# A change to a kernel

A Trainium2 kernel in raw Bass. Each change is traced through the code before it is run; then its result is given, and at the end why.

## The inputs

From the reference program:

~~~python
kernel_name = 'mk_hybrid_d1_jaxref_r8_18f616'
~~~

The reference program's inputs, by name, type and shape:

~~~text
L0_attn_a_x: float32 [16, 256, 128]
L0_attn_a_c_attn_w: float32 [384, 128]
L0_attn_a_c_attn_b: float32 [384]
L0_attn_a_q2l_w: float32 [32, 8]
L0_attn_a_q2l_b: float32 [32]
L0_attn_a_kv2l_w: float32 [32, 8]
L0_attn_a_kv2l_b: float32 [32]
L0_attn_a_l2o_w: float32 [8, 32]
L0_attn_a_l2o_b: float32 [8]
L0_attn_a_wqk_w: float32 [32, 32]
L0_attn_a_wqk_b: float32 [32]
L0_attn_a_cproj_w: float32 [128, 128]
L0_attn_a_cproj_b: float32 [128]
L0_attn_b_Wq: float32 [128, 128]
L0_attn_b_bq: float32 [128]
L0_attn_b_Wk: float32 [128, 128]
L0_attn_b_bk: float32 [128]
L0_attn_b_Wv: float32 [128, 128]
L0_attn_b_bv: float32 [128]
L0_attn_b_Wo: float32 [128, 128]
L0_attn_b_bo: float32 [128]
L0_ffn_gate_w: float32 [128, 8]
L0_ffn_gate_b: float32 [8]
L0_ffn_w1: float32 [8, 128, 512]
L0_ffn_b1: float32 [8, 512]
L0_ffn_w2: float32 [8, 512, 128]
L0_ffn_b2: float32 [8, 128]
~~~

## The kernel

This version passes the check below. Parts that the changes do not touch are left out, as marked.

~~~python
from contextlib import ExitStack
import itertools
import numpy as np
import concourse.bass as bass
from concourse import mybir
F32 = mybir.dt.float32
F32R = mybir.dt.float32r
BF16 = mybir.dt.bfloat16
F16 = mybir.dt.float16
I32 = mybir.dt.int32
ALU = mybir.AluOpType
ACT = mybir.ActivationFunctionType
AX = mybir.AxisListType.X
P = 128
B, S, D = 16, 256, 128
T = B * S
NT = T // P
H, HD, L = 16, 8, 32
G = 4
CH = 512
NCH = T // CH
CT = CH // P
UNITS = 8
E, F = 8, 512
FT = F // P
ROWS = 256
RB = ROWS // P
# ... lines 28 to 40 stand in the diff
_at = 0
for _name, _n in (("ident", P), ("cos", S), ("sin", S), ("block_no", BLOCKS), ("token_no", NH), ("prefer", E),
                  ("stack", 2), ("one24", 1),
                  ("head_mask", H), ("group_mask", G), ("rep8", P), ("rep32", P), ("sel", P),
                  ("stack8", P), ("causal", P), ("before", P), ("lane_no", P)):
# ... lines 46 to 79 left out
        self.eng, self.sem, self.base, self.n = eng, sem, 0, 0
# ... lines 81 to 95 left out
    def __init__(self, kind, g, c, bank, by_act=("query", "key", "query2", "out_t", "gate_t")):
        self.kind, self.g, self.c, self.bank = kind, g, c, bank
# ... lines 98 to 104 left out
        s.before = last.get(s.bank)
# ... lines 106 to 134 left out
        self.at = number(self.steps)
# ... lines 136 to 153 left out
class Plan:
    FIRST = [("prep", 0, 7), ("query", 0, 6), ("key", 0, 5), ("query", 1, 7), ("key", 1, 6), ("value", 0, 4)]
    EARLY = [("query", 0), ("key", 0), ("query", 1), ("key", 1), ("query", 2), ("key", 2), ("query", 3), ("key", 3)]
# ... lines 157 to 176 left out
        self.at = number(self.steps)
    def find(self, kind, g, c):
        return self.at[kind, g, c]
def norm_b(c):
    return c + 1 if c < 3 else 2 * c - 2
def gate_norm_b(c):
    return 2 * c + 5 if c < 5 else c + 9
# ... lines 184 to 201 stand in the diff
        return c - 2, gate_norm_b(c - 2), (range(0, 1), range(1, 2), range(2, 4))[u], 1
    return None
# ... lines 204 to 216 stand in the diff
    x_tiles = x.rearrange("b s d -> (b s) d").rearrange("(t p) d -> p t d", p=P)
    out_tiles = out.rearrange("b s d -> (b s) d").rearrange("(t p) d -> p t d", p=P)
    normed = nc.dram_tensor("normed", [T, D], F32, kind="Internal").ap()
    normed_tiles = normed.rearrange("(t p) d -> p t d", p=P)
    rows_out = nc.dram_tensor("expert_rows", [TILES * ROWS, D], F32, kind="Internal").ap()
    with ExitStack() as ctx:
        def sb(name, shape, dt=F32, scope=ctx):
            return scope.enter_context(nc.sbuf_tensor(name, shape, dt))
        def sem(name):
            return ctx.enter_context(nc.semaphore(name))
        X = sb("X", [P, NT, D])
        C = sb("C", [P, KEPT_W])
        ident = C[:, _COLS["ident"][0]:_COLS["ident"][1]]
        def con(name, rows=P):
# ... lines 231 to 236 left out
        W1 = sb("W1", [P, E * F])
# ... lines 238 to 264 left out
        slot_of = sb("slot_of", [P, 2 * NT], I32)
# ... lines 266 to 269 left out
        gap, gap_exp, exp_sum = (sb(name, [P, NT]) for name in ("gap", "gap_exp", "exp_sum"))
# ... lines 271 to 276 left out
        slot_f = sb("slot_f", [P, 2, NT])
        block_i = sb("block_i", [P, 2, NT], I32)
        block_f = sb("block_f", [P, 2, NT], F16)
        lane_f = sb("lane_f", [P, 2, NT], F16)
# ... lines 281 to 287 stand in the diff
        v_aug = sb("v_aug", [P, 2, CT, H, L])
        with ExitStack() as prep:
            C_prep = sb("C_prep", [P, CONST_W - KEPT_W], F32, prep)
            cw = sb("cw", [P, 3, D], F32, prep)
            cp = sb("cp", [P, D], F32, prep)
            wb = sb("wb", [P, 4, D], F32, prep)
            wo_turned = sb("wo_turned", [P, D], F32, prep)
            cp_turned = sb("cp_turned", [P, D], F32, prep)
# ... lines 296 to 314 left out
            bias_part = sb("bias_part", [P, 2], F32, prep)
        first_hot, second_hot = sb("first_hot", [P, NT, E]), sb("second_hot", [P, NT, E])
# ... lines 317 to 325 stand in the diff
            M = sb("M", [P, 2, P], F32, att)
            PT = sb("PT", [P, 2, 2, 3, 2, P], F32, att)
            o_t = sb("o_t", [P, 2, CH], F32, att)
            Y = sb("Y", [P, CT, D], F32, att)
# ... lines 330 to 333 left out
            with ExitStack() as only_a:
# ... lines 335 to 344 left out
            qs = sb("qs", [P, 2, G, 2, S], F32R, att)
            ks = sb("ks", [P, 2, G, 2, S], F32R, att)
# ... lines 347 to 360 stand in the diff
        r_bank, h_bank, y_bank = bank[6:8], (bank[0:2], bank[2:4]), bank[4:6]
        first_loaded = sem("first_loaded")
        weights_loaded = sem("weights_loaded")
        const_loaded = sem("const_loaded")
        x1_loaded = sem("x1_loaded")
        x2_loaded = sem("x2_loaded")
        b1_loaded = sem("b1_loaded")
        x0_loaded = sem("x0_loaded")
        rest_loaded = sem("rest_loaded")
        experts_loaded = sem("experts_loaded")
        constant_ready = sem("constant_ready")
        wo_ready = sem("wo_ready")
        pe_prep = sem("pe_prep")
        dve_prep = sem("dve_prep")
        dve_own = sem("dve_own")
        att_sems = {n: {k: sem(f"{n}_{k}") for k in (
            "w_ready", "freed_act", "freed_dve", "hi_ready", "queries_ready", "keys_ready", "s_ready", "max_ready", "mt_ready",
            "st_ready", "exp_done", "masked", "pv_ready", "o_copied", "ln_ready", "var_ready", "rstd_ready", "root_ready", "biased")} for n in "ab"}
        att_sems["a"].update({k: sem(f"a_{k}") for k in (
            "mt_copied", "queries_swapped", "keys_swapped", "straight_ready", "queries_roped", "keys_roped", "key_hi_ready", "query_hi_ready")})
# ... lines 381 to 389 stand in the diff
        block = ctx.enter_context(nc.Block())
        N_FIRST, N_WEIGHTS, N_REST = 9, 3, 12
        @block.sync
        def _(sp):
# ... lines 394 to 397 left out
            with nc.allow_non_contiguous_dma(reason="small transposed weights"):
                for dst, src in small:
                    sp.dma_start(dst, src).then_inc(first_loaded, 16)
                sp.dma_start(l2o_row[:, :], l2o_b.rearrange("(a o) -> a o", a=1)).then_inc(weights_loaded, 16)
                sp.dma_start(b3[:, :], c_attn_b.rearrange("(s p) -> p s", p=P)).then_inc(weights_loaded, 16)
            for dst, src in ((cp[:, :], cproj_w), (layers["a"]["out_b"][:, :], cproj_b.partition_broadcast(P)),
                             (layers["b"]["out_b"][:, :], bo.partition_broadcast(P)), (layers["b"]["v_bias"][:, :], bv.partition_broadcast(P))):
                sp.dma_start(dst, src).then_inc(rest_loaded, 16)
            sp.dma_start(X[:, CT:2 * CT, :], x_tiles[:, CT:2 * CT, :]).then_inc(x1_loaded, 16)
            sp.dma_start(X[:, 2 * CT:NT, :], x_tiles[:, 2 * CT:NT, :]).then_inc(x2_loaded, 16)
            sp.dma_start(W1[:, :].rearrange("p (e f) -> p e f", e=E), w1.rearrange("e d f -> d e f")).then_inc(experts_loaded, 16)
            sp.dma_start(W2[:, :].rearrange("p (e k d) -> p e k d", e=E, k=FT), w2.rearrange("e (k p) d -> p e k d", p=P)).then_inc(experts_loaded, 16)
            with nc.allow_non_contiguous_dma(reason="biases as columns"):
                sp.dma_start(b1_cols[:, :].rearrange("p (e k) -> p e k", e=E), b1.rearrange("e (k p) -> p e k", p=P)).then_inc(b1_loaded, 16)
            for n, e_ in (("a", "1"), ("b", "2")):
                m, me = att_sems[n], moe_sems[e_]
# ... lines 414 to 425 stand in the diff
                sp.wait_ge(moe_sems["2"]["got_used"], 2 * CT * (c + 1))
                sp.dma_start(out_tiles[:, c * CT:(c + 1) * CT, :], X[:, c * CT:(c + 1) * CT, :]).then_inc(stored, 16)
            sp.wait_ge(stored, 16 * NCH)
        @block.gpsimd
        def _(pool):
            nc.gpsimd.memset(neg_half[:, :], -0.5).then_inc(constant_ready, 1)
            pool.wait_ge(constant_ready, 1)
            def root(m, nth, which=0):
# ... lines 434 to 436 left out
                nc.gpsimd.tensor_tensor(shift[:, which, :], neg_mean[:, which, :], rstd[:, which, :], ALU.mult).then_inc(m["rstd_ready"], 1)
# ... lines 438 to 442 left out
            def add_bias(m, w, c, nth):
                pool.wait_ge(m["ln_ready"], nth)
                xs = X[:, c * CT:(c + 1) * CT, :]
                nc.gpsimd.tensor_tensor(xs, xs, w["out_b"][:, :].unsqueeze(1).broadcast_to([P, CT, D]), ALU.add).then_inc(m["biased"], 1)
            def gather_rows(m, i):
# ... lines 448 to 461 stand in the diff
                turned = [0]
                def start_rope(s):
                    which = 0 if s.kind == "query" else 1
                    pool.wait_ge(m["freed_act"], s.freed)
                    nc.gpsimd.tensor_tensor(two(straight[:, which, :]), two(whole[:, which, :]), con("cos").unsqueeze(1).broadcast_to([P, 2, S]),
                                            ALU.mult).then_inc(m["straight_ready"], 1)
                    turned[0] += 1
                def end_rope(s):
                    which = 0 if s.kind == "query" else 1
                    pool.wait_ge(m["straight_ready"], turned[0])
                    pool.wait_ge(m["keys_swapped" if which else "queries_swapped"], s.stacked)
                    dst = k_w[:, :] if which else q_rope[:, s.g % 2, :]
                    nc.gpsimd.tensor_tensor(dst, straight[:, which, :], swapped[:, which, :],
                                            ALU.add).then_inc(m["keys_roped" if which else "queries_roped"], 1)
                def key_low(i):
                    pool.wait_ge(m["key_hi_ready"], i + 1)
                    nc.gpsimd.tensor_tensor(k_l[:, i % 3, :, :], two(k_w[:, :]), k_h[:, i % 3, :, :].bitcast(F32), ALU.subtract).then_inc(m["keys_ready"], 1)
# ... lines 479 to 484 left out
                for unit in range(NCH * UNITS):
# ... lines 486 to 494 left out
                    if statistics_a(unit) is not None:
                        root(m, normal_a(unit + 1)[1])
                    if u == 7:
# ... lines 498 to 503 stand in the diff
                    pool.wait_ge(m["freed_act"], s.freed)
                    nc.gpsimd.tensor_tensor(ks[:, s.c % 2, s.g, :, :].rearrange("p b s -> p (b s)"), whole[:, 1, :],
                                            minus[:, 1, :].bitcast(F32), ALU.add).then_inc(m["keys_ready"], 1)
# ... lines 507 to 509 left out
                for unit in range(NCH * UNITS):
                    c, u = divmod(unit, UNITS)
# ... lines 512 to 517 left out
                    if gathers_at(unit):
                        gather_results("1", *gathers_at(unit))
                    if root_at(unit):
                        root(m, *root_at(unit))
                    if u == 1:
# ... lines 523 to 551 stand in the diff
                for r in range(4):
                    pool.wait_ge(m[f"stored{r}"], 16 * len(range(r, TILES, 4)))
# ... lines 554 to 572 left out
        def _(dve):
            own = Order(dve, dve_own)
            v = nc.vector
            def tile_statistics(c, tiles, which=0):
                for t in tiles:
                    own.did(v.bn_stats(stats[:, which, t, :], X[:, c * CT + t, :]))
# ... lines 579 to 646 left out
            def weights_b():
# ... lines 648 to 651 left out
                for copy in range(3):
                    cols = slice(copy * HD, (copy + 1) * HD)
# ... lines 654 to 672 left out
            def closing(m, w, s, pairs_first):
# ... lines 674 to 703 left out
                elif s.kind == "out":
                    dve.wait_ge(m["w_ready"], s.made)
                    dve.wait_ge(m["biased"], s.c + 1)
                    xs = X[:, s.c * CT:(s.c + 1) * CT, :].rearrange("p t d -> p (t d)")
# ... lines 708 to 724 left out
            def pair_max(m, unit, pair):
                dve.wait_ge(m["s_ready"], 2 * unit + pair + 1)
                banks, cols = slice(2 - 2 * pair, 4 - 2 * pair), slice((2 - 2 * pair) * L, (4 - 2 * pair) * L, L)
# ... lines 728 to 735 left out
            def choose(part, lo, hi, me):
                n, at, here = hi - lo, slice(lo, hi), slice(lo % NH, lo % NH + hi - lo)
                values, first, hot = (logit[:, at, :], top[0], first_hot) if part < 2 else (rest[:, here, :], top[1], second_hot)
# ... lines 739 to 753 left out
            def weigh(h, me):
                at = slice(h * NH, (h + 1) * NH)
                dve.wait_ge(me["exp_ready"], h + 1)
                own.then(v.tensor_scalar(exp_sum[:, at], gap_exp[:, at], 1.0, None, ALU.add))
                own.then(v.reciprocal(weight[0][:, at], exp_sum[:, at]))
                own.did(v.tensor_tensor(weight[1][:, at], weight[0][:, at], gap_exp[:, at], ALU.mult))
# ... lines 760 to 826 left out
                v.tensor_copy(source[:, 0:blocks], table2[:, 0, 0:blocks]).then_inc(me["slots_ready"], 1)
# ... lines 828 to 834 left out
                v.tensor_copy(source[:, EARLY * RB:], table2[:, 1, EARLY * RB:]).then_inc(me["slots_ready"], 1)
# ... lines 836 to 841 left out
            def late_experts():
                n, at = TILES - EARLY, slice(EARLY, TILES)
                every = tiles_to[0:1, :, :].rearrange("p s e -> p (s e)")
# ... lines 845 to 854 left out
            def route_first(m, w, me, plan, unit):
# ... lines 856 to 865 left out
                elif d == 7:
                    offsets(0)
                elif d == 8:
                    slots(0)
                elif d == 9:
                    slots_of(0)
                elif d == 10:
                    lanes(0)
                elif d in (11, 12):
                    lane_hots(0, d - 11)
                elif d in (13, 14):
# ... lines 877 to 884 stand in the diff
                return dve.value_load(expert_of[0:1, bass.ds(i, 1)], min_val=0, max_val=E - 1)
            def split_rows(m, i):
# ... lines 887 to 911 stand in the diff
                        dve.wait_ge(m["freed_dve"], s.freed)
                        for part in range(4):
                            choose(part, NT - CT, NT, me)
                v.memset(scratch1[:, :], 0.0).then_inc(attended[n], 1)
                dve.wait_ge(attended[n], 1)
            def attention_a():
                m, w, plan = att_sems["a"], layers["a"], PlanA()
                def swap(s):
# ... lines 920 to 923 left out
                    v.tensor_tensor(pair, pair, con("sin").unsqueeze(1).broadcast_to([P, 2, S]),
                                    ALU.mult).then_inc(m["keys_swapped" if which else "queries_swapped"], 1)
                def query_low(i):
                    dve.wait_ge(m["query_hi_ready"], i + 1)
                    v.tensor_tensor(q_l[:, i % 3, :, :].rearrange("p b s -> p (b s)"), q_w[:, :],
                                    q_h[:, i % 3, :, :].rearrange("p b s -> p (b s)").bitcast(F32), ALU.subtract).then_inc(m["queries_ready"], 1)
# ... lines 930 to 966 left out
            def attention_b():
                m, w, plan = att_sems["b"], layers["b"], Plan()
                def join_max(unit):
                    c, u = divmod(unit, UNITS)
                    dve.wait_ge(m["mt_ready"], unit + 1)
                    v.tensor_tensor(q_aug[:, :, :], PS[:, 0:2, 3 * P:4 * P],
                                    qs[:, c % 2, u % G, u // G, :].bitcast(F32).rearrange("p (b q) -> p b q", b=2), ALU.add).then_inc(m["aug_ready"], 1)
# ... lines 974 to 978 left out
                for unit in range(NCH * UNITS):
# ... lines 980 to 983 left out
                    if c and adds_at(unit):
                        chunk, rows = adds_at(unit)
                        add_expert_rows("1", chunk, rows, False)
# ... lines 987 to 991 left out
                        closing(m, w, plan.late[unit], False)
# ... lines 993 to 1002 stand in the diff
                        if adds_at(unit) and rows[0] % 2:
                            dve.wait_ge(moe_sems["1"]["got_used"], chunk * 2 * CT + rows[0] + 1)
                            tile_statistics(chunk, range(rows[0] // 2, rows[0] // 2 + 1))
                        if u == 6:
                            dve.wait_ge(m["freed_dve"], plan.find("out", 0, c - 1).freed)
                            tile_statistics(c - 1, range(CT), 1)
                        if u == 7:
                            end_statistics(m, 1)
                    route_first(m, w, moe_sems["2"], plan, unit)
                close(m, w, plan, "b")
            def experts(n):
                m = moe_sems[n]
                def finish(i):
                    r, e = i % 4, expert(i)
                    if i >= 4:
                        dve.wait_ge(m[f"stored{r}"], 16 * (i // 4))
                    dve.wait_ge(m["down_ready"], i + 1)
                    v.tensor_tensor(y_rows[:, r, :, :], y_bank[r % 2][:, 0:ROWS].rearrange("p (b d) -> p b d", b=RB),
                                    b2_rows[:, bass.ds(e, 1), :].broadcast_to([P, RB, D]), ALU.add).then_inc(m["y_ready"], 1)
                def route_second(i):
                    if i == 0:
                        dve.wait_ge(m["rank_ready"], 1)
                        own.then(v.tensor_copy(rank[:, :, :].rearrange("p t e -> p (t e)"), y_bank[1][:, 0:(NH + 1) * E]))
# ... lines 1026 to 1047 stand in the diff
                    if i == TABLE_AT:
# ... lines 1049 to 1076 stand in the diff
                    v.memset(scratch2[:, :], 0.0)
            attention_a()
# ... lines 1079 to 1081 left out
            for c in range(RESULTS // (2 * CT), NCH):
                add_expert_rows("2", c, range(2 * CT))
        @block.scalar
        def _(act):
            s = nc.scalar
            def normal(n, c, nth, sent, tiles=range(CT), which=0):
                m = att_sems[n]
                act.wait_ge(m["rstd_ready"], nth)
                if sent > 0:
                    act.wait_ge(kept[n][(sent - 1) // 4], 16 * ((sent - 1) % 4 + 1))
# ... lines 1092 to 1104 left out
            def copy_o(m, batch):
                act.wait_ge(m["pv_ready"], (batch + 1) * G)
                s.activation(o_t[:, batch % 2, :], bank[6], ACT.Copy).then_inc(m["o_copied"], 1)
            def gap_exponent(n, h):
                m, at = moe_sems[n], slice(h * NH, (h + 1) * NH)
                act.wait_ge(m["gap_ready"], h + 1)
                s.activation(gap_exp[:, at], gap[:, at], ACT.Exp).then_inc(m["exp_ready"], 1)
            def turned_high(m, i):
                r = i % 4
                act.wait_ge(m["turned"], i + 1)
                if i >= 2:
                    act.wait_ge(m["up_ready"], i - 1)
                s.activation(xg_hi[:, r % 2, :], r_bank[r % 2][:, 0:ROWS], ACT.Copy).then_inc(m["turned_hi"], 1)
            def gelu(m, i):
                r = i % 4
                if i == EARLY:
                    act.wait_ge(m["slots_ready"], 2)
                e = act.value_load(expert_of[0:1, bass.ds(i, 1)], min_val=0, max_val=E - 1)
                act.wait_ge(m["up_ready"], i + 1)
                if i >= 2:
                    act.wait_ge(m["down_ready"], i - 1)
                for k in range(FT):
# ... lines 1127 to 1143 stand in the diff
                def step(st):
                    at = bank[st.bank]
# ... lines 1146 to 1151 left out
                    elif st.kind == "query2":
# ... lines 1153 to 1157 left out
                        s.activation(q_h[:, (st.stacked - 1) % 3, :, :].rearrange("p b s -> p (b s)"), q_w[:, :], ACT.Copy).then_inc(m["query_hi_ready"], 1)
# ... lines 1159 to 1171 left out
                for unit in range(NCH * UNITS):
# ... lines 1173 to 1184 left out
                    if normal_a(unit):
                        chunk, nth, tiles = normal_a(unit)
                        normal("a", chunk, nth, 0 if tiles[0] else c - 1, tiles)
                    if plan.close[unit]:
                        step(plan.close[unit])
# ... lines 1190 to 1195 stand in the diff
                            first_highs(moe_sems["1"])
                        normal("a", st.c, gate_norm_b(st.c), st.c if st.c == NCH - 1 else 0, range(2, 4) if st.c < NCH - 1 else range(CT))
                        if st.c == NCH - 1:
                            gelu(moe_sems["1"], 0)
                    step(st)
            def attention_b():
# ... lines 1202 to 1220 left out
                for unit in range(NCH * UNITS):
# ... lines 1222 to 1230 left out
                    if normal_at(unit):
                        chunk, nth, tiles, which = normal_at(unit)
                        normal("b", chunk, nth, 0 if tiles[0] else c - 1 - which, tiles, which)
# ... lines 1234 to 1239 stand in the diff
                            first_highs(moe_sems["2"])
                        normal("b", st.c, gate_norm_b(st.c), st.c, range(CT), 1)
                        if st.c == NCH - 1:
                            gelu(moe_sems["2"], 0)
                    step(st)
            def experts(n):
                m = moe_sems[n]
                for i in range(TILES):
                    if i + 2 < TILES:
# ... lines 1249 to 1259 stand in the diff
            act.dma_start(X[:, 0:CT, :], x_tiles[:, 0:CT, :]).then_inc(x0_loaded, 16)
            act.dma_start(C_prep[:, :], const[:, KEPT_W:CONST_W]).then_inc(first_loaded, 16)
# ... lines 1262 to 1275 left out
        def _(pe):
            t_ = nc.tensor
# ... lines 1278 to 1306 left out
            def product(o, w_hi, w_lo, x_hi, x_lo, start=True):
                t_.matmul(o, w_hi, x_hi, start=start, stop=False, skip_group_check=True)
                t_.matmul(o, w_lo, x_hi, start=False, stop=False, skip_group_check=True)
                return t_.matmul(o, w_hi, x_lo, start=False, stop=True, skip_group_check=True)
# ... lines 1311 to 1328 left out
            def common(m, w, plan, s, nth, batches, moe):
# ... lines 1330 to 1334 left out
                elif s.kind == "value":
                    pe.wait_ge(m["freed_dve"], plan.find("prep", 0, s.c).freed)
                    for t in range(CT):
                        cols = slice(t * P, (t + 1) * P)
                        ins = product(at[:, cols], x_hi[:, s.c % 2, cols], x_lo[:, s.c % 2, cols], w["v_hi"][:, :], w["v_lo"][:, :])
                elif s.kind in ("query", "key"):
                    pe.wait_ge(m["freed_dve"], plan.find("prep", 0, s.c).freed)
                    cols, which = slice(s.g * P, (s.g + 1) * P), 0 if s.kind == "query" else 1
# ... lines 1343 to 1372 left out
            def turn_max(m, unit):
                pe.wait_ge(m["max_ready"], unit + 1)
                for q in range(2):
                    ins = t_.transpose(bank[q][:, 3 * P:4 * P], M[:, q, :], ident)
                ins.then_inc(m["mt_ready"], 1)
            def weighted(m, unit, g, b_, at):
# ... lines 1379 to 1381 left out
                for kb in range(2):
                    for j in range(G):
                        ins = t_.matmul(bank[6][j * L:(j + 1) * L, at + kb * P:at + S], v_aug[:, unit // UNITS % 2, 2 * b_ + kb, g * G + j, :],
                                        PT[:, unit % 2, j // 2, 1 - kb:3 - 2 * kb, j % 2, :], start=(unit % G == 0 and kb == 0), stop=(g % 2 == 1 and kb == 1),
                                        skip_group_check=True)
# ... lines 1387 to 1407 stand in the diff
                pe.wait_ge(m["slots_ready"], 1)
                for i in range(2):
                    turn_rows(m, i)
                up(m, 0)
            def attention_a():
                m, w, plan = att_sems["a"], layers["a"], PlanA()
                def step(s):
                    bank_free(m, s)
                    if s.kind == "query2":
                        pe.wait_ge(m["queries_roped"], s.stacked)
                        t_.matmul(bank[s.bank], wqk_blk[:, :], q_rope[:, s.g % 2, :], start=True, stop=True).then_inc(m["w_ready"], 1)
                    else:
                        common(m, w, plan, s, norm_b(s.c) if s.kind == "prep" else gate_norm_b(s.c), range(4), moe_sems["1"])
                def phase(unit, pair, next_unit):
                    turned, straight = [(2 * pair + h, 4 + h) for h in range(2)], [(2 - 2 * pair + h, 2 - 2 * pair + h) for h in range(2)]
                    rows = [slice(j * L, (j + 1) * L) for j in range(G)]
                    i, b_ = divmod(unit, 2)
# ... lines 1425 to 1453 left out
                def value_product(unit):
                    i, b_ = divmod(unit, 2)
# ... lines 1456 to 1497 left out
            def attention_b():
# ... lines 1499 to 1502 left out
                def scores(unit):
                    c, u = divmod(unit, UNITS)
                    b_, g = divmod(u, G)
                    pe.wait_ge(m["freed_dve"], plan.find("query", g, c).freed)
                    pe.wait_ge(m["keys_ready"], plan.find("key", g, c).stacked)
                    for j in range(G):
                        rows = slice(j * L, (j + 1) * L)
                        t_.matmul(bank[j][:, 0:P], qs[rows, c % 2, g, b_, 0:P], ks[rows, c % 2, g, b_, 0:P], start=False, stop=False, skip_group_check=True)
                    for j in range(G):
                        rows = slice(j * L, (j + 1) * L)
# ... lines 1513 to 1515 left out
                def turned_scores(unit, pair):
                    c, u = divmod(unit, UNITS)
                    b_, g = divmod(u, G)
# ... lines 1519 to 1521 left out
                    for k in range(2):
                        rows = slice((2 * pair + k) * L, (2 * pair + k + 1) * L)
                        t_.matmul(bank[4 + k][:, P:3 * P], ks[rows, c % 2, g, b_, 0:P], q_aug[rows, :, :].rearrange("p b q -> p (b q)"), start=True, stop=False,
                                  skip_group_check=True)
                    for k in range(2):
                        rows = slice((2 * pair + k) * L, (2 * pair + k + 1) * L)
# ... lines 1528 to 1530 left out
                def value_product(unit):
                    c, u = divmod(unit, UNITS)
                    b_, g = divmod(u, G)
# ... lines 1534 to 1628 left out
~~~

## The check

Each version is built for the chip and then run in the instruction-level simulator with its race detector on. The run must end, and the outputs must be finite and agree with the reference within bounds. A version can fail by a data race, a semaphore race, a deadlock, NaN or inf, wrong values, a read of memory that it has not written, or a refusal by the build. The simulator fills memory that was never written with NaN and refuses most reads of bytes that still belong to an earlier tile.

## Change 1, to the kernel above

~~~diff
--- before.py
+++ after.py
@@ -28,13 +28,16 @@
 TILES = 2 * T // ROWS + E - 1
 BLOCKS = TILES * RB
 NH = NT // 2
+AHEAD = 8
+BY_DMA = 11
+RING = 4 * CT
 EARLY = -(-(2 * NH * P - E * (ROWS - 1)) // ROWS)
 FIRST_DONE = 2 * NH * P // ROWS + E - 1
 FIRST_BLOCKS = FIRST_DONE * RB
-RESULTS_AT = FIRST_DONE + 5
-RESULTS = 4 * CT
-HIGH_BY_ACT = EARLY + 1
-TABLE_AT = EARLY - 3
+RESULTS_AT = FIRST_DONE + AHEAD + 1
+ADDED_AT = FIRST_DONE + 5
+RESULTS = 6 * CT
+TABLE_AT = EARLY - 2
 EPS = 1e-5
 MASKED = -1e30
 _COLS = {}
@@ -184,18 +187,17 @@
 def gathers_at(unit):
     c, u = divmod(unit, UNITS)
     if c == 0:
-        return (2, range(2 * u, 2 * u + 2)) if u < 4 else (3, range(2 * u - 8, 2 * u - 6))
+        return (3, range(2 * u, 2 * u + 2)) if u < 4 else None
     return (c + 3, range(u, u + 1)) if c + 3 < NCH else None
 def adds_at(unit):
     c, u = divmod(unit, UNITS)
     if c == 0:
-        return (2, range(2 * u - 2, 2 * u)) if 1 <= u < 5 else (3, range(2 * u - 10, 2 * u - 8)) if u else None
-    chunk, k = (c + 3, u - 2) if u >= 2 else (c + 2, u + 6)
-    return (chunk, range(k, k + 1)) if chunk < NCH else None
+        return (3, range(2 * u - 2, 2 * u)) if 1 <= u < 5 else None
+    return (c + 3, range(u - 2, u - 1)) if u >= 2 and c + 3 < NCH else (c + 2, range(u + 6, u + 7)) if u < 2 <= c < NCH - 2 else None
 def normal_at(unit):
     c, u = divmod(unit, UNITS)
     if c == 0:
-        return (2, norm_b(2), range(CT), 0) if u == 5 else None
+        return (2, norm_b(2), range(CT), 0) if u == 3 else None
     if u in (5, 6) and c + 2 < NCH:
         return c + 2, norm_b(c + 2), range(2 * u - 10, 2 * u - 8), 0
     if u < 3 and c > 1:
@@ -204,13 +206,13 @@
 def root_at(unit):
     c, u = divmod(unit, UNITS)
     if c == 0:
-        return (norm_b(2), 0) if u == 4 else None
+        return (norm_b(2), 0) if u == 2 else None
     if u == 3 and c + 2 < NCH:
         return norm_b(c + 2), 0
     return (gate_norm_b(c - 1), 1) if u == 7 else None
 CLOSING = ("turn", "out_t", "out", "gate_t", "gate")
 def results_at(i):
-    k = 2 * (i - RESULTS_AT)
+    k = 2 * i
     return (k // (2 * CT), range(k % (2 * CT), k % (2 * CT) + 2)) if 0 <= k < RESULTS else None
 def program(nc, x, c_attn_w, c_attn_b, q2l_w, q2l_b, kv2l_w, kv2l_b, l2o_w, l2o_b, wqk_w, wqk_b, cproj_w, cproj_b,
             Wq, bq, Wk, bk, Wv, bv, Wo, bo, gate_w, gate_b, w1, b1, w2, b2, const, out):
@@ -281,7 +283,6 @@
         table1 = sb("table1", [P, FIRST_BLOCKS])
         table2 = sb("table2", [P, 2, BLOCKS])
         source = sb("source", [P, BLOCKS], I32)
-        emap_f = sb("emap_f", [1, TILES, 3 * E])
         emap_s = sb("emap_s", [1, 4, TILES])
         expert_of = sb("expert_of", [1, TILES], I32)
         weight = [sb(f"weight{k}", [P, NT]) for k in range(2)]
@@ -317,9 +318,11 @@
         chosen_b = sb("chosen_b", [P, NT, E], BF16)
         rest, work = sb("rest", [P, NH, E]), sb("work", [P, NH, E])
         logit = sb("logit", [P, NT, E])
-        lane_hot = sb("lane_hot", [P, 2, P, NH], F16)
         block_hot = sb("block_hot", [P, 2, BLOCKS, NH], F16)
-        got = sb("got", [P, 2 * CT, D])
+        with ExitStack() as hot:
+            lane_hot = sb("lane_hot", [P, 2, P, NH], F16, hot)
+        got = sb("got", [P, RING, D])
+        emap_f = sb("emap_f", [1, TILES, 3 * E])
         with ExitStack() as att:
             x_hi = sb("x_hi", [P, 2, CH], F32R, att)
             x_lo = sb("x_lo", [P, 2, CH], F32R, att)
@@ -347,14 +350,17 @@
             q_aug = sb("q_aug", [P, 2, P], F32R, att)
             minus = sb("minus", [P, 2, CH], F32R, att)
         with ExitStack() as moe:
-            xg = sb("xg", [P, 4, RB, D], F32, moe)
+            xg = sb("xg", [P, AHEAD, RB, D], F32, moe)
             xg_hi = sb("xg_hi", [P, 2, ROWS], F32R, moe)
             xg_lo = sb("xg_lo", [P, 2, ROWS], F32R, moe)
-            w1_hi = sb("w1_hi", [P, 2, F], F32R, moe)
-            w1_lo = sb("w1_lo", [P, 2, F], F32R, moe)
             hid = sb("hid", [P, 2, FT, ROWS], F32, moe)
             b2_rows = sb("b2_rows", [P, E, D], F32, moe)
             y_rows = sb("y_rows", [P, 4, RB, D], F32, moe)
+            sb("kept_free", [P, 800], F32, moe)
+            every_hi = sb("every_hi", [P, E * F], F32R, moe)
+            every_lo = sb("every_lo", [P, E * F], F32R, moe)
+            w1_hi = sb("w1_hi", [P, 4, F], F32R, moe)
+            w1_lo = sb("w1_lo", [P, 4, F], F32R, moe)
         PS = ctx.enter_context(nc.psum_tensor("PS", [P, 8, 512], F32))
         bank = [PS[:, k, :] for k in range(8)]
         w_bank = bank[6:8]
@@ -381,9 +387,11 @@
         att_sems["b"].update({k: sem(f"b_{k}") for k in ("aug_ready", "queries_minus")})
         moe_sems = {n: {k: sem(f"m{n}_{k}") for k in (
             "gap_ready", "exp_ready", "mask_ready", "rank_ready", "rank_copied", "hots_ready", "table_ready", "table_copied", "slots_ready",
-            "row0", "row1", "row2", "row3", "turned", "turned_hi", "split", "high", "staged", "up_ready", "gelu_ready",
+            "turned", "turned_hi", "split", "high", "low", "staged", *(f"sent{r}" for r in range(4)), "up_ready", "gelu_ready",
             "down_ready", "bias_ready", "y_ready", "stored0", "stored1", "stored2", "stored3",
-            *(f"got{k}" for k in range(2 * CT)), "got_used")} for n in "12"}
+            "got_used")} for n in "12"}
+        rows_landed = [sem(f"rows{r}") for r in range(AHEAD)]
+        got_landed = [sem(f"got{k}") for k in range(RING)]
         kept = {n: [sem(f"kept{h}_{n}") for h in range(2)] for n in "ab"}
         attended = {n: sem(f"attended_{n}") for n in "ab"}
         stored = sem("stored")
@@ -414,12 +422,26 @@
                 def keep(c, nth):
                     sp.wait_ge(m["ln_ready"], nth)
                     sp.dma_start(normed_tiles[:, bass.ds(c * CT, CT), :], xn[:, :, :]).then_inc(kept[n][c // 4], 16)
-                for c in range(NCH):
+                def weights(i):
+                    if i == EARLY:
+                        sp.wait_ge(me["slots_ready"], 2)
+                    e = sp.value_load(expert_of[0:1, bass.ds(i, 1)], min_val=0, max_val=E - 1)
+                    for ring, every in ((w1_hi, every_hi), (w1_lo, every_lo)):
+                        sp.dma_start(ring[:, i % 4, :].bitcast(F32), every[:, bass.ds(e * F, F)].bitcast(F32)).then_inc(me[f"sent{i % 4}"], 16)
+                for c in range(NCH - 1):
                     keep(c, gate_norm_b(c))
+                sp.wait_ge(me["slots_ready"], 1)
+                sp.wait_ge(me["low"], E // 2)
+                for i in range(4):
+                    weights(i)
+                keep(NCH - 1, gate_norm_b(NCH - 1))
                 sp.wait_ge(attended[n], 1)
                 sp.dma_start(b2_rows[:, :, :].rearrange("p e d -> p (e d)"), b2.rearrange("e d -> (e d)").partition_broadcast(P)).then_inc(me["bias_ready"], 16)
                 for i in range(TILES):
                     r = i % 4
+                    if i + 4 < BY_DMA:
+                        sp.wait_ge(me["up_ready"], i + 1)
+                        weights(i + 4)
                     sp.wait_ge(me["y_ready"], i + 1)
                     sp.dma_start(rows_out[bass.ds(i * ROWS, ROWS), :].rearrange("(b p) d -> p b d", p=P), y_rows[:, r, :, :]).then_inc(me[f"stored{r}"], 16)
             for c in range(NCH):
@@ -448,14 +470,17 @@
                 for b_ in range(RB):
                     k = i * RB + b_
                     nc.gpsimd.indirect_dma_start(
-                        out=xg[:, i % 4, b_, :], out_offset=None, in_=normed if i >= EARLY else normed[0:NH * P, :],
-                        in_offset=bass.IndirectOffsetOnAxis(ap=source[:, k:k + 1], axis=0)).then_inc(m[f"row{i % 4}"], 16)
+                        out=xg[:, i % AHEAD, b_, :], out_offset=None, in_=normed if i >= EARLY else normed[0:NH * P, :],
+                        in_offset=bass.IndirectOffsetOnAxis(ap=source[:, k:k + 1], axis=0)).then_inc(rows_landed[i % AHEAD], 16)
             def first_rows(n, att):
                 m = moe_sems[n]
                 pool.wait_ge(m["slots_ready"], 1)
                 pool.wait_ge(kept[att][0], 16 * 4)
                 for i in range(4):
                     gather_rows(m, i)
+            def early_rows(n):
+                for i in range(4, AHEAD):
+                    gather_rows(moe_sems[n], i)
             def attention_a():
                 m, w, plan = att_sems["a"], layers["a"], PlanA()
                 two = lambda ap: ap.rearrange("p (b s) -> p b s", b=2)
@@ -498,6 +523,7 @@
                         add_bias(m, w, c, norm_b(c))
                 first_rows("1", "a")
                 root(m, gate_norm_b(NCH - 1))
+                early_rows("1")
             def attention_b():
                 m, w, plan = att_sems["b"], layers["b"], Plan()
                 def stack_keys(s):
@@ -523,29 +549,33 @@
                         add_bias(m, w, c, norm_b(c))
                 first_rows("2", "b")
                 root(m, gate_norm_b(NCH - 1), 1)
+                early_rows("2")
             def gather_results(n, c, rows=range(2 * CT)):
                 m = moe_sems[n]
                 for k in rows:
                     t, which = c * CT + k // 2, k % 2
-                    if c:
-                        pool.wait_ge(m["got_used"], 2 * CT * (c - 1) + k + 1)
+                    turn, at = divmod(c * 2 * CT + k, RING)
+                    if turn:
+                        pool.wait_ge(m["got_used"], (turn - 1) * RING + at + 1)
                     nc.gpsimd.indirect_dma_start(
-                        out=got[:, k, :], out_offset=None, in_=rows_out if c >= RESULTS // (2 * CT) else rows_out[0:FIRST_DONE * ROWS, :],
-                        in_offset=bass.IndirectOffsetOnAxis(ap=slot_of[:, which * NT + t:which * NT + t + 1], axis=0)).then_inc(m[f"got{k}"], 16)
+                        out=got[:, at, :], out_offset=None, in_=rows_out if c >= RESULTS // (2 * CT) else rows_out[0:FIRST_DONE * ROWS, :],
+                        in_offset=bass.IndirectOffsetOnAxis(ap=slot_of[:, which * NT + t:which * NT + t + 1], axis=0)).then_inc(got_landed[at], 16)
             def experts(n):
                 m = moe_sems[n]
                 att = "a" if n == "1" else "b"
-                for i in range(4, TILES):
+                for i in range(AHEAD, TILES):
                     if i == EARLY:
                         pool.wait_ge(m["slots_ready"], 2)
                         pool.wait_ge(kept[att][1], 16 * 4)
-                    pool.wait_ge(m["turned"], i - 3)
+                    pool.wait_ge(m["turned"], i - AHEAD + 1)
                     gather_rows(m, i)
-                    if results_at(i):
-                        if i == RESULTS_AT:
-                            for r in range(4):
-                                pool.wait_ge(m[f"stored{r}"], 16 * len(range(r, FIRST_DONE, 4)))
-                        gather_results(n, *results_at(i))
+                    if i == RESULTS_AT:
+                        for r in range(4):
+                            pool.wait_ge(m[f"stored{r}"], 16 * len(range(r, FIRST_DONE, 4)))
+                    if i >= RESULTS_AT:
+                        gather_results(n, *results_at(i - RESULTS_AT))
+                for j in range(TILES - RESULTS_AT, RESULTS // 2):
+                    gather_results(n, *results_at(j))
                 if n == "1":
                     root(att_sems["b"], 1)
                     root(att_sems["b"], 2, 1)
@@ -877,8 +907,6 @@
                     hots(0, d - 13, me)
                 elif d == 15:
                     early_experts()
-                elif d == 16:
-                    weigh(0, me)
                 elif d == 17:
                     first_sources(me)
             def expert(i):
@@ -887,25 +915,34 @@
                 r = i % 4
                 dve.wait_ge(m["turned_hi"], i + 1)
                 v.tensor_tensor(xg_lo[:, r % 2, :], r_bank[r % 2][:, 0:ROWS], xg_hi[:, r % 2, :].bitcast(F32), ALU.subtract).then_inc(m["split"], 1)
+            def lows(m, k):
+                cols = slice(2 * k * F, 2 * (k + 1) * F)
+                dve.wait_ge(m["high"], k + 1)
+                v.tensor_tensor(every_lo[:, cols], W1[:, cols], every_hi[:, cols].bitcast(F32), ALU.subtract).then_inc(m["low"], 1)
             def stage(m, i):
+                if i < BY_DMA:
+                    return
                 r, e = i % 4, expert(i)
+                dve.wait_ge(m["up_ready"], i - 3)
                 w = W1[:, bass.ds(e * F, F)]
-                if i >= HIGH_BY_ACT:
-                    dve.wait_ge(m["up_ready"], i - 1)
-                    v.tensor_copy(w1_hi[:, r % 2, :], w).then_inc(m["high"], 1)
-                dve.wait_ge(m["high"], i + 1)
-                v.tensor_tensor(w1_lo[:, r % 2, :], w, w1_hi[:, r % 2, :].bitcast(F32), ALU.subtract).then_inc(m["staged"], 1)
+                v.tensor_copy(w1_hi[:, r, :], w).then_inc(m["staged"], 1)
+                dve.wait_ge(m["staged"], (i - BY_DMA) * 2 + 1)
+                v.tensor_tensor(w1_lo[:, r, :], w, w1_hi[:, r, :].bitcast(F32), ALU.subtract).then_inc(m["staged"], 1)
             def close(m, w, plan, n):
                 me = moe_sems["1" if n == "a" else "2"]
                 for s in plan.epilogue:
                     closing(m, w, s, n == "a")
+                    if s.kind == "turn":
+                        dve.wait_ge(experts_loaded, 32)
+                        lows(me, 0)
+                        lows(me, 1)
                     if s.kind == "out":
                         dve.wait_ge(m["freed_dve"], s.freed)
                         statistics(m, NCH - 1, 1 if n == "b" else 0)
-                        dve.wait_ge(experts_loaded, 32)
-                        for i in range(2):
-                            stage(me, i)
-                            split_rows(me, i)
+                        lows(me, 2)
+                        lows(me, 3)
+                        split_rows(me, 0)
+                        split_rows(me, 1)
                         for part in range(4):
                             choose(part, NH, NT - CT, me)
                     if s.kind == "gate" and s.c == NCH - 1:
@@ -993,10 +1030,10 @@
                     if c == 0:
                         if adds_at(unit):
                             add_expert_rows("1", *adds_at(unit))
-                        if u == 4:
+                        if u == 2:
                             statistics(m, 2)
                         if u == 7:
-                            tile_statistics(3, range(3))
+                            tile_statistics(3, range(CT))
                     else:
                         if u == 3 and c + 2 < NCH:
                             end_statistics(m)
@@ -1026,22 +1063,22 @@
                         v.memset(mark[:, 3:4], 0.0).then_inc(m["rank_copied"], 1)
                         own.then(v.tensor_tensor(rank[:, :, :], rank[:, :, :], each_tile(count[:, 0, :], NH + 1), ALU.add))
                         own.then(v.tensor_copy(count[:, 0, :], rank[:, NH, :]))
-                        weigh(1, m)
                     elif i == 1:
                         tile_counts(1)
                         lay_out(1)
+                    elif i == 2:
                         offsets(1)
-                    elif i == 2:
                         slots(1)
+                    elif i == 3:
                         slots_of(1)
-                    elif i == 3:
                         lanes(1)
+                    elif i == 4:
                         lane_hots(1, 0)
-                    elif i == 4:
                         lane_hots(1, 1)
+                    elif i == 5:
                         hots(1, 0, m)
-                    elif i == 5:
                         hots(1, 1, m)
+                    elif i == 6:
                         late_experts()
                 dve.wait_ge(m["bias_ready"], 16)
                 for i in range(TILES):
@@ -1049,28 +1086,33 @@
                         dve.wait_ge(m["table_ready"], 1)
                         sources(m, r_bank[(TABLE_AT + 2) % 2][:, ROWS:ROWS + BLOCKS])
                     if i + 2 < TILES:
-                        stage(m, i + 2)
                         split_rows(m, i + 2)
                     finish(i)
                     if i < TABLE_AT:
                         route_second(i)
-                    if results_at(i - 1):
-                        add_expert_rows(n, *results_at(i - 1), False)
-                    if n == "1" and i == RESULTS_AT + CT + 1:
+                    if i >= ADDED_AT:
+                        add_expert_rows(n, *results_at(i - ADDED_AT), False)
+                    if n == "1" and i == ADDED_AT + CT:
                         dve.wait_ge(m["got_used"], 2 * CT)
                         statistics(att_sems["b"], 0)
-                    if n == "1" and i == TILES - 1:
+                    if n == "1" and i == ADDED_AT + 2 * CT:
                         dve.wait_ge(m["got_used"], 4 * CT)
                         statistics(att_sems["b"], 1, 1)
+                    if i == TABLE_AT + 1:
+                        weigh(0, m)
+                for j in range(TILES - ADDED_AT, RESULTS // 2):
+                    add_expert_rows(n, *results_at(j), j == RESULTS // 2 - 1)
+                weigh(1, m)
             def add_expert_rows(n, c, rows, settle=True):
                 m = moe_sems[n]
                 for k in rows:
                     t, which = c * CT + k // 2, k % 2
-                    dve.wait_ge(m[f"got{k}"], c * 16 + 16)
+                    turn, at = divmod(c * 2 * CT + k, RING)
+                    dve.wait_ge(got_landed[at], 16 * (turn + 1 + (2 * NT // RING if n == "2" else 0)))
                     if which:
                         dve.wait_ge(m["got_used"], c * (2 * CT) + k)
                     xs = X[:, bass.ds(t, 1), :].rearrange("p a d -> p (a d)")
-                    ins = v.scalar_tensor_tensor(xs, got[:, k, :], weight[which][:, bass.ds(t, 1)], xs, ALU.mult, ALU.add)
+                    ins = v.scalar_tensor_tensor(xs, got[:, at, :], weight[which][:, bass.ds(t, 1)], xs, ALU.mult, ALU.add)
                     ins.then_inc(m["got_used"], 1)
                 if settle:
                     dve.wait_ge(m["got_used"], c * (2 * CT) + (rows[-1] + 1))
@@ -1127,17 +1169,14 @@
                     ins = s.activation(hid[:, r % 2, k, :], h_bank[r % 2][k // 2][:, k % 2 * ROWS:(k % 2 + 1) * ROWS], ACT.Gelu,
                                        bias=b1_cols[:, bass.ds(e * FT + k, 1)])
                 ins.then_inc(m["gelu_ready"], 1)
-            def weights_high(m, i):
-                r, e = i % 4, act.value_load(expert_of[0:1, bass.ds(i, 1)], min_val=0, max_val=E - 1)
-                if i >= 2:
-                    act.wait_ge(m["up_ready"], i - 1)
-                s.activation(w1_hi[:, r % 2, :], W1[:, bass.ds(e * F, F)], ACT.Copy).then_inc(m["high"], 1)
+            def highs(m, k):
+                cols = slice(2 * k * F, 2 * (k + 1) * F)
+                s.activation(every_hi[:, cols], W1[:, cols], ACT.Copy).then_inc(m["high"], 1)
             def first_highs(m):
                 act.wait_ge(b1_loaded, 16)
-                act.wait_ge(m["slots_ready"], 1)
-                act.wait_ge(experts_loaded, 32)
+                for k in range(2, E // 2):
+                    highs(m, k)
                 for i in range(2):
-                    weights_high(m, i)
                     turned_high(m, i)
             def attention_a():
                 m, w, plan = att_sems["a"], layers["a"], PlanA()
@@ -1190,6 +1229,9 @@
                     if unit == plan.ROUTE + 4:
                         gap_exponent("1", 0)
                 copy_o(m, NCH * UNITS // G - 1)
+                act.wait_ge(experts_loaded, 32)
+                for k in range(2):
+                    highs(moe_sems["1"], k)
                 for st in plan.epilogue:
                     if st.kind == "gate_t":
                         if st.c == NCH - 1:
@@ -1234,6 +1276,9 @@
                     if unit == plan.ROUTE + 4:
                         gap_exponent("2", 0)
                 copy_o(m, NCH * UNITS // G - 1)
+                act.wait_ge(experts_loaded, 32)
+                for k in range(2):
+                    highs(moe_sems["2"], k)
                 for st in plan.epilogue:
                     if st.kind == "gate_t":
                         if st.c == NCH - 1:
@@ -1249,11 +1294,7 @@
                         turned_high(m, i + 2)
                     if i + 1 < TILES:
                         gelu(m, i + 1)
-                    if i + 2 < HIGH_BY_ACT:
-                        if i + 2 == EARLY:
-                            act.wait_ge(m["slots_ready"], 2)
-                        weights_high(m, i + 2)
-                    if i == 0:
+                    if i == TILES - 2:
                         gap_exponent(n, 1)
                     if n == "1" and i == TILES - 3:
                         normal("b", 0, 1, 0)
@@ -1387,21 +1428,25 @@
                 ins.then_inc(m["pv_ready"], 1)
             def turn_rows(m, i):
                 r = i % 4
-                pe.wait_ge(m[f"row{r}"], 16 * (i // 4 + 1) * RB)
+                before = 0 if m is moe_sems["1"] else len(range(i % AHEAD, TILES, AHEAD))
+                pe.wait_ge(rows_landed[i % AHEAD], 16 * (before + i // AHEAD + 1) * RB)
                 if i >= 2:
                     pe.wait_ge(m["split"], i - 1)
                 for b_ in range(RB):
-                    ins = t_.transpose(r_bank[r % 2][:, b_ * P:(b_ + 1) * P], xg[:, r, b_, :], ident)
+                    ins = t_.transpose(r_bank[r % 2][:, b_ * P:(b_ + 1) * P], xg[:, i % AHEAD, b_, :], ident)
                 ins.then_inc(m["turned"], 1)
             def up(m, i):
                 r = i % 4
                 pe.wait_ge(m["split"], i + 1)
-                pe.wait_ge(m["staged"], i + 1)
+                if i < BY_DMA:
+                    pe.wait_ge(m[f"sent{r}"], 32 * (i // 4 + 1))
+                else:
+                    pe.wait_ge(m["staged"], (i - BY_DMA) * 2 + 2)
                 if i >= 2:
                     pe.wait_ge(m["gelu_ready"], i - 1)
                 for k in range(FT):
                     cols = slice(k * P, (k + 1) * P)
-                    ins = product(h_bank[r % 2][k // 2][:, k % 2 * ROWS:(k % 2 + 1) * ROWS], w1_hi[:, r % 2, cols], w1_lo[:, r % 2, cols],
+                    ins = product(h_bank[r % 2][k // 2][:, k % 2 * ROWS:(k % 2 + 1) * ROWS], w1_hi[:, r, cols], w1_lo[:, r, cols],
                                   xg_hi[:, r % 2, :], xg_lo[:, r % 2, :])
                 ins.then_inc(m["up_ready"], 1)
             def first_tiles(m):
~~~

### Trace

1. The diff, hunk by hunk.
 - Constants: AHEAD=8, BY_DMA=11, RING=16; `RESULTS_AT`, `ADDED_AT`, `RESULTS`, `TABLE_AT` change; `HIGH_BY_ACT` goes.
 - `gathers_at`, `adds_at`, `normal_at`, `root_at`, `results_at`: new schedule for layer 1's results.
 - Buffers: `lane_hot` is scoped, so `got` (now 16 slots) can take its bytes; `emap_f` now stands behind `got`; `xg` has 8 slots; `every_hi`, `every_lo` and 4-slot `w1_hi`, `w1_lo` are added.
 - Semaphores: `low`, `sent0..3`, `rows_landed`, `got_landed`.
 - SP: `weights(i)` copies expert weights into the `w1` rings.
 - Pool: `early_rows`, 8-deep gathers, ring gathers of results.
 - DVE: `lows`, a new `stage`, `close`, `route_second` respread, the loop of `experts`.
 - ACT: `highs` replaces `weights_high`.
 - PE: `turn_rows` and `up` get new waits.

2. Numbers. T=4096, NT=32, NH=16, TILES=32+7=39. EARLY=ceil(2056/256)=9, FIRST_DONE=16+7=23, RESULTS_AT=32, ADDED_AT=28, RESULTS=24, TABLE_AT=7.

3. Do the result gathers and adds meet? Pool issues pair j at i=32+j for j=0..6, then j=7..11 after its loop. DVE adds pair j at i=28+j for j=0..10, then j=11. At DVE i=28 the gather is Pool's at i=32, which needs `turned` >= 25 (tile 24) and the stores of tiles 0..22. Tile 22 is finished at DVE i=22, so no cycle arises. Pair 8 has flat rows 16 and 17: turn 1, at 0 and 1, `got_used` >= 1 and 2, met at DVE i=28. Pair 11 needs `got_used` >= 8, met at i=31. In attention_b chunk 3 is flat 24..31, slots 8..15, waiting for 9..16. These agree.

4. Does `got_landed` count right across layers? One layer makes 64 gathers into 16 slots, 4 per slot, and the offset for layer 2 is 2*32//16=4. `rows_landed` has `before` = 5 for slots 0..6 and 4 for slot 7, matching 39 tiles over 8 slots. Each tile adds 32, and slot reuse waits for `turned` >= i-7, so two tiles never share a count in flight. The Trainium skill's DMA page says only the full 16 proves a landing; the full sum is what these waits ask for.

5. `got` over `lane_hot`: both are 8192 bytes per partition. In the expert phase `lane_hot` is filled by i=4 and used up for the table read at i=7; `got` is first written behind Pool i=32. In attention_b the adds end at unit 41. First-half routing needs the gate of chunk 3, whose normal stands at c=5; `ROUTE` itself is left out. Nothing printed contradicts the order.

6. `weights` on SP, first trips. It waits for `slots_ready` >= 1 and `low` >= 4, then sends tiles 0..3. `low` comes from `lows(0..3)`: 0 and 1 after `turn`, 2 and 3 after the last statistics. ACT gives `highs` 0 and 1 after the last `copy_o`, 2 and 3 at the start of `first_highs`, before `turned_high`. PE's `up(0)` waits for `sent0` >= 32, two copies of 16. SP has `keep(7)` after the weights, but the weights need nothing from `keep(7)`. No cycle here.

7. `weights`, middle and last trips. In SP's loop, `if i + 4 < BY_DMA` holds for i=0..6, so tiles 4..10 are sent, each after `up_ready` >= i+1. At i=5 tile 9 waits for `slots_ready` >= 2, given by `sources` at DVE i=7. Before that, of SP's stores `finish(5)` and `finish(6)` ask only for those of tiles 1 and 2, already issued. SP's block is released, provided PE's table product precedes `turn_rows(9)`; those PE lines are left out.

8. Who fills the ring for tiles 11..38? SP sends nothing past 10. PE's `up` has for these `pe.wait_ge(m["staged"], (i - BY_DMA) * 2 + 2)`, so `up(11)` waits for `staged` >= 2. The only printed increments of `staged` are the two in `stage`: `v.tensor_copy(w1_hi[:, r, :], w).then_inc(m["staged"], 1)` and the subtraction after it. The question is who calls `stage`.

9. In the old code the callers were `close`, with `stage(me, i)` for i in 0..1, and the loop of `experts`, with `stage(m, i + 2)`. The diff removes the first with its `for i in range(2):`. In the loop it shows `-                        stage(m, i + 2)` above `split_rows(m, i + 2)`, and no added line calls `stage` again. The new loop body is printed in full: `sources` at i=7, `split_rows`, `finish`, `route_second`, `add_expert_rows`, two statistics and `weigh(0, m)`. `finish` and `split_rows` are printed and contain no call. `route_second` is printed from both sides and its branches call only routing helpers.

10. Could an unseen, unchanged line call it? The old `stage` ran once per tile through 0,1 and i+2=2..38, all 39 tiles, and its counts (`i + 1` in the `high` wait and in PE's old `staged` wait) matched one call per tile. A further caller would have overrun them in the passing code. So `stage` is left defined but uncalled.

11. Running it forward: PE reaches `up(11)`, with `staged` at 0. In order on its queue, PE never issues that product, so `up_ready` stops at 11. ACT's `gelu(11)` waits for `up_ready` >= 12. `down_ready` does not reach 12, and DVE's `finish(11)` waits for it. SP waits for `y_ready` >= 12, Pool for more `turned`. Every engine stands still in layer 1, before any output is stored, on every schedule.

12. The remaining places, briefly. `weigh(0, m)` at i=8 waits for `exp_ready` >= 1, given in the attention phase; ACT's second exponent at i=37 precedes the final `weigh(1, m)`. Early `xg` slots 4..7 cover the bytes of `x_lo`, written after `root` for the last chunk; what else reads `x_lo` then is left out. The `every_*` buffers lie beyond `kept_free`, over attention buffers whose sizes are partly unseen; the total cannot be formed.

13. Weighing: one certain fault stands, the `staged` wait at `up(11)` that no instruction increments. Overlap races in the aliased attention bytes are possible but unsupported by printed lines. The forecast is a hang: the run should stop in layer 1's expert phase with PE waiting at tile 11.

Verdict before the run: it deadlocks (chance of passing: 3 in 100).

### Result

The version deadlocked.

~~~text
DeadlockException: Deadlock detected!
simulate(): machine quiescent with 5 timeline(s) still parked — deadlock:
  Core 0: PE is stuck at I-18865 (EventSemaphore, just before kernel.py:1349): m1_staged (Sem176) is 0 and must be >= 2. Nothing found on this core adds to it.
  Core 0: DVE is stuck at I-26509 (FusedRegOps, just before kernel.py:1057): m1_down_ready (Sem183) is 10 and must be >= 11. PE I-18920 (Matmult, kernel.py:1625) would add 1, but comes 28 instructions after I-18865, where PE is stuck; 28 more instructions would add to it.
  Core 0: PL is stuck at I-1597 (RegisterMove, just before kernel.py:472): m1_turned (Sem171) is 13 and must be >= 14. PE I-18924 (Matmult, kernel.py:1436) would add 1, but comes 31 instructions after I-18865, where PE is stuck; 25 more instructions would add to it.
  Core 0: ACT is stuck at I-8736 (EventSemaphore, just before kernel.py:1169): m1_up_ready (Sem181) is 11 and must be >= 12. PE I-18877 (Matmult, kernel.py:1351) would add 1, but comes 12 instructions after I-18865, where PE is stuck; 27 more instructions would add to it.
  Core 0: SP is stuck at I-329 (DMACopy, kernel.py:446): m1_y_ready (Sem185) is 10 and must be >= 11. DVE I-4530 (TensorTensor, kernel.py:1057) would add 1, but comes 1 instruction after I-26509, where DVE is stuck; 28 more instructions would add to it.
~~~

## Trying a fix

Step 9 found this: the loop of `experts` lost `stage(m, i + 2)`, so `m1_staged` stays at 0 where PE's `up(11)` asks for 2. The other four parked engines follow from PE. A repair that keeps the split at `BY_DMA`, with the later tiles left to `stage`, must call `stage` once for each of tiles 11 to 38, in order.

~~~diff
--- before.py
+++ after.py
@@ -1087,4 +1087,5 @@
                         sources(m, r_bank[(TABLE_AT + 2) % 2][:, ROWS:ROWS + BLOCKS])
                     if i + 2 < TILES:
+                        stage(m, i + 2)
                         split_rows(m, i + 2)
                     finish(i)
~~~

DVE stages tile 11 at i=9 after `up_ready` >= 8, so tile 7 has left slot 3; tile 38 comes at i=36. `stage` gives two increments a tile, and `up(11)` and `up(38)` ask for 2 and 56, exactly the sums then due. Tiles below `BY_DMA` return at once. No wait points forward, so no new cycle arises. The remaining risk is a hidden race in the late result adds or in layer 2's aliased buffers, which the hang kept from running. Chance of passing: 84 in 100.

The patched version passed the check.

The run confirms that the restored call meets PE's `staged` waits to the end of both expert layers and that no hidden fault shows in the simulator; the patched version was not run on a chip. It cures the fault and gives up no part of the change. By the printed waits, calling `stage(m, i + 2)` just after `split_rows(m, i + 2)` should also serve, but that order was not run. The hunks passed together, so none is proven alone.

## Why change 1 failed

The deciding rule comes from the code and the message: a wait that no increment can meet never ends. Before the change, `stage` ran once for every tile, so PE's `pe.wait_ge(m["staged"], i + 1)` always had its producer. The change gives tiles below `BY_DMA` to SP's copies but leaves the later tiles to `stage`, which still had to be called. A chip would hang too.

The trace in hindsight. The forecast of a hang at tile 11 was right. Steps 8 to 10 decided it and hold: they listed the increments of `staged`, then the callers of `stage`, and found none.

Step 11 is false in two numbers. It says "DVE's `finish(11)` waits" for `down_ready` 12; the message has DVE waiting for 11, which is `finish(10)`. It says "SP waits for `y_ready` >= 12"; the value is 11. PE stood at `up(11)` before the products of tile 10 that raise `down_ready`.

The result settles step 7's doubt: PE reached tile 11, so the table product did not block tile 9. Steps 5 and 12 rested partly on left-out lines. The failing run ended before the result gathers; the patched version keeps those lines and passed the simulator.

To carry over. When a change splits a loop's work between two producers at a threshold, check that the producer for the tiles past the threshold is still called, by listing every increment of the semaphore its consumer waits on.
